# A change to a kernel

A Trainium2 kernel in raw Bass. Each change is traced through the code before it is run; then its result is given, and at the end why.

## The inputs

From the reference program:

~~~python
kernel_name = 'mk_seq_preln_d1_jaxref_r8_92be91'
_drawn_inputs = setup_inputs
def setup_inputs(seed: int=0):
    np.random.seed(seed)
    _w = jnp.asarray
    def _L0_attn_setup():
        import jax, jax.numpy as jnp
        import numpy as np
        B, L, D = (2, 256, 256)
        H, HK = (32, 8)
        HD = D // H
        W = 128
        key = jax.random.key(seed)
        ks = jax.random.split(key, 5)
        s = 1.0 / np.sqrt(D).astype(np.float32)
        return {'x': jax.random.normal(ks[0], (B, L, D), jnp.float32), 'wq': jax.random.normal(ks[1], (D, D), jnp.float32) * s, 'wk': jax.random.normal(ks[2], (D, HK * HD), jnp.float32) * s, 'wv': jax.random.normal(ks[3], (D, HK * HD), jnp.float32) * s, 'wo': jax.random.normal(ks[4], (D, D), jnp.float32) * s}
    _L0_attn_in = _L0_attn_setup()
    def _L0_ffn_setup():
        import jax, jax.numpy as jnp
        import numpy as np
        E, TOPK, H, I, NSH = (8, 2, 256, 640, 2)
        B, S = (2, 128)
        key = jax.random.key(seed)
        ks = jax.random.split(key, 8)
        sc = 0.02
        return {'x': jax.random.normal(ks[0], (B, S, H), dtype=jnp.float32), 'w_router': jax.random.normal(ks[1], (E, H), dtype=jnp.float32), 'wg': jax.random.normal(ks[2], (E, I, H), dtype=jnp.float32) * sc, 'wu': jax.random.normal(ks[3], (E, I, H), dtype=jnp.float32) * sc, 'wd': jax.random.normal(ks[4], (E, H, I), dtype=jnp.float32) * sc, 'sg': jax.random.normal(ks[5], (NSH, I, H), dtype=jnp.float32) * sc, 'su': jax.random.normal(ks[6], (NSH, I, H), dtype=jnp.float32) * sc, 'sd': jax.random.normal(ks[7], (NSH, H, I), dtype=jnp.float32) * sc}
    _L0_ffn_in = _L0_ffn_setup()
    _d = {'L0_attn_x': _L0_attn_in['x'], 'L0_attn_wq': _L0_attn_in['wq'], 'L0_attn_wk': _L0_attn_in['wk'], 'L0_attn_wv': _L0_attn_in['wv'], 'L0_attn_wo': _L0_attn_in['wo'], 'L0_ffn_w_router': _L0_ffn_in['w_router'], 'L0_ffn_wg': _L0_ffn_in['wg'], 'L0_ffn_wu': _L0_ffn_in['wu'], 'L0_ffn_wd': _L0_ffn_in['wd'], 'L0_ffn_sg': _L0_ffn_in['sg'], 'L0_ffn_su': _L0_ffn_in['su'], 'L0_ffn_sd': _L0_ffn_in['sd']}
    _x0 = _d['L0_attn_x']
    _d['L0_attn_x'] = jax.random.normal(jax.random.fold_in(jax.random.key(seed), 1), (2, 1024, 256), dtype=_x0.dtype)
    del _x0
    return _d
def setup_inputs(seed=0):
    import zlib
    import numpy as np
    out = dict(_drawn_inputs(seed))
    spreads = {}
    factors = {'L0_ffn_w_router': 3.41, 'L0_ffn_wg': 2.991, 'L0_ffn_wu': 2.963, 'L0_ffn_wd': 2.961}
    for name, (base, spread) in spreads.items():
        noise = np.random.default_rng([zlib.crc32(name.encode()), seed]).standard_normal(out[name].shape)
        drawn = base * np.exp(spread * noise) if base else spread * noise
        out[name] = jnp.asarray(drawn.astype(out[name].dtype))
    for name, factor in factors.items():
        out[name] = (out[name] * factor).astype(out[name].dtype)
    return out
~~~

## The kernel

This version passes the check below. Parts that the changes do not touch are left out, as marked.

~~~python
from contextlib import ExitStack
import numpy as np
import concourse.bass as bass
from concourse import mybir
P = 128
B, L, D = 2, 1024, 256
T = B * L
NT = T // P
H, KV, HD = 32, 8, 8
REP = H // KV
BAND = 128
E, TOPK, I, NSH = 8, 2, 640, 2
KD = D // P
KI = I // P
NC = 4
CT = T // NC
# ... lines 17 to 22 left out
BOUNDED = 40.0
ROUNDING = 1.02
TWO_ONES = 1.0 + 0x3F80 / 2.0 ** 23
PARTS = 3
# ... lines 27 to 31 left out
HALF = P // 2
assert PAIR_ROWS + FIRST_PART <= HALF
# ... lines 34 to 36 left out
assert KI * D == BW
# ... lines 38 to 50 left out
FIRST = 1
# ... lines 52 to 73 left out
def exponentials():
    plain = iter([(PLAIN, a, kt) for a in range(QP) for kt in plain_of(a)])
    special = {j: (kind, a, None) for kind, where in ((MIXED, MIXED_AT), (MERGED, MERGED_AT)) for a, j in enumerate(where)}
    return [special[j] if j in special else next(plain) for j in range(len(special) + sum(len(plain_of(a)) for a in range(QP)))]
EXPS = exponentials()
# ... lines 79 to 94 left out
def issue_order():
    order = [e for products, _ in TURNS for e in products if isinstance(e, int)]
# ... lines 97 to 99 left out
ISSUE = issue_order()
ISSUE_NO = {e: i for i, e in enumerate(ISSUE)}
def buffers():
    buf = {}
    for i, e in enumerate(ISSUE):
# ... lines 105 to 133 left out
def value_order():
    order = [v for back in range(2) for _, values in TURNS for v in values if len(v) == 2 + back]
    order = [unit(*v[0:2]) for v in order]
    assert sorted(order) == list(range(UNITS))
    return {k: i for i, k in enumerate(order)}
# ... lines 139 to 143 left out
def masks_before(k):
    a, kt = UNIT[k]
    m = 3 + 4 * (a - 1)
    if kt in plain_of(a):
        return None
    if a == 0:
        return {source_of(0): 2, own_of(0): 3}[k]
    return {below_of(a): m + 2, source_of(a): m + 3, own_of(a): m + 4}[k]
STEPS = NSH * KI
XT_BANK = (4, 6, 6, 6)
FIRST_O = (6, 2 * BUF[NEXP - 3])
TURN = {1: -1, 2: 6, 3: 13}
def turned(step, after):
# ... lines 157 to 162 stand in the diff
    k_scr = nc.dram_tensor("k_scr", [PARTS, NG * HD, L], BF16).ap()
    shift_scr = nc.dram_tensor("shift_scr", [NG, SHIFT_ROWS, REP * KT, P], BF16).ap()
    w_scr = nc.dram_tensor("w_scr", [E * BLOCKS, P, 2, BW], F32).ap()
    o_scr = nc.dram_tensor("o_scr", [QC, NG, REP, 2 * HD, CT], F32).ap()
    xn_scr = nc.dram_tensor("xn_scr", [T + P, D], F32).ap()
    ctx = ExitStack()
    with ctx:
        def sb(name, shape, dt=F32):
            return ctx.enter_context(nc.sbuf_tensor(name, shape, dt))[tuple(slice(None) for _ in shape)]
        def sem(name):
            return ctx.enter_context(nc.semaphore(name))
        xres = sb("xres", [P, NT, D])
        ident = sb("ident", [P, P])
# ... lines 176 to 191 left out
        column = sb("column", [P, P])
# ... lines 193 to 206 left out
        before = sb("before", [P, P], BF16)
# ... lines 208 to 215 left out
        def at(name, shape, dt, word):
            return nc.alloc_sbuf_tensor_at(name, shape, dt, offset=start + 4 * word)[tuple(slice(None) for _ in shape)]
# ... lines 218 to 224 left out
        parts = at("parts", [P, 2, 3, PARTS, CT], BF16, 0)
# ... lines 226 to 278 left out
        kst = carve(2 * L // 2).bitcast(BF16).rearrange("p (s k) -> p s k", s=2)
# ... lines 280 to 284 left out
        norm_row = carve(6)
# ... lines 286 to 295 left out
        hidT = x2_words[:, 4 * D:4 * D + 2 * 2 * I].rearrange("p (s w k t) -> p s w k t", s=2, w=2, k=KI)
# ... lines 297 to 300 left out
        ps = ctx.enter_context(nc.psum_tensor("ps", [P, 8, 512], F32))[:, :, :]
# ... lines 302 to 321 left out
        c_xlo, s_hi, s_split, e_xlo, e_hThi, r_pos, r_pos_hot, r_place = (sem(n) for n in (
            "c_xlo", "s_hi", "s_split", "e_xlo", "e_hThi", "r_pos", "r_pos_hot", "r_place"))
        s_gu, s_act, s_hid, s_down, s_out = (sem(n) for n in ("s_gu", "s_act", "s_hid", "s_down", "s_out"))
        e_in = [sem("e_in0"), sem("e_in1")]
        e_tx, e_xT, e_gu, e_act, e_hid, e_th, e_hT, e_mm, e_y = (sem(n) for n in (
            "e_tx", "e_xT", "e_gu", "e_act", "e_hid", "e_th", "e_hT", "e_mm", "e_y"))
# ... lines 328 to 331 left out
        shift_low, shift_high = sem("shift_low"), sem("shift_high")
# ... lines 333 to 337 left out
        a_sq, a_norm, u_norm, u_top, u_root, u_row, u_flag = (sem(n) for n in (
            "a_sq", "a_norm", "u_norm", "u_top", "u_root", "u_row", "u_flag"))
        u_shift, u_step, a_normax = sem("u_shift"), sem("u_step"), sem("a_normax")
# ... lines 341 to 353 left out
        def layernorm(eng, src, dst, base, n0, xn_done, round_, sums=True):
# ... lines 355 to 369 left out
            for t in range(TPC):
                last = nc.vector.tensor_scalar(dst(t), src(t), meanvar[:, t, 0:1], rstd[:, t:t + 1],
                                               ALU.subtract, ALU.mult)
# ... lines 373 to 391 left out
        def store_parts(eng, c):
            b, qc = divmod(c, QC)
            for m in range(3):
# ... lines 395 to 397 left out
                eng.dma_start(rows.rearrange("a r t -> r a t"), parts[0:r, qc, m, :, :]).then_inc(qk_stored[qc], 16)
        @block.sync
        def _(sp):
# ... lines 401 to 404 left out
            for one in (*qk_stored, m_scores, shift_stored, *o_stored, c_proj, c_kept, m_shift, s_hid, s_out, e_xT,
                        e_hid, e_hT, e_y, e_xlo, e_mm, *w_stored, a_vsb, a_normax, c_lsb):
# ... lines 407 to 417 left out
            def load_all_products(n):
                for r in range(PARTS):
                    sp.dma_start(gqst[r * 24:(r + 1) * 24, :, :],
                                 q_scr[:, ds(n, 1)].rearrange("a o d x -> (o d) a x")).then_inc(m_in, 16)
                    sp.dma_start(gkst[r * 24:(r + 1) * 24, :],
                                 k_scr[r, ds(n * HD, HD), :].unsqueeze(1).to_broadcast([HD, PARTS, L])) \
                        .then_inc(m_in, 16)
            def load_stack(n, s):
                for half in range(2):
                    x0, r0 = half * (REP // 2 * L), half * HALF + FIRST_PART
                    for r, m in enumerate(PARTNERS):
# ... lines 429 to 431 left out
                        sp.dma_start(kst[r0:r0 + m * HD, s, :],
                                     k_scr[r, ds(n * HD, HD), :].unsqueeze(1).to_broadcast([HD, m, L])) \
# ... lines 434 to 446 left out
            def load_shift(n, s, landed):
                for half in range(2):
                    r0, n0 = half * HALF + 1, half * (REP // 2 * KT)
# ... lines 450 to 567 left out
        def _(pool):
# ... lines 569 to 578 left out
            for p, rows in enumerate((xn_scr, out)):
                pool.dma_start(rows[T:T + P, :], zero).then_inc(e_added[p], 16)
            step(nc.gpsimd.memset(headsum[:, :, :], 1.0))
            for w, rows in enumerate((REP * HD, HD)):
# ... lines 583 to 599 left out
            nc.gpsimd.iota(column[:, :], [[1, P]], base=0, channel_multiplier=0,
# ... lines 601 to 609 left out
            pool.wait_ge(a_xn, 2)
            step(nc.gpsimd.memset(vaug[:, :, :, :], 0.0))
            nc.gpsimd.memset(vaug[:, :, :, HD:2 * HD], 1.0).then_inc(vaug_ready, 1)
            pool.wait_ge(vaug_ready, 1)
            nc.gpsimd.memset(kst[:, :, :].bitcast(F32), TWO_ONES).then_inc(const, 1)
            pool.wait_ge(qst_zero, 1)
            pool.wait_ge(const, N_CONST)
            for half in range(2):
                pool.dma_start(qst[half * HALF:half * HALF + 1, :, :, :], kst[8 + 2 * half:10 + 2 * half, :, :]) \
                    .then_inc(qst_ones, 16)
            pool.wait_ge(a_xn, NC)
            for side, own in enumerate((True, False)):
                step(nc.gpsimd.memset(keep[:, side, :], 1.0))
# ... lines 623 to 629 stand in the diff
                                         base=(KT - 1) * P, pattern=[[-1, wide]], channel_multiplier=1))
            nc.gpsimd.affine_select(out=bandmask[:, :], in_=bandmask[:, :], compare_op=ALU.is_ge, fill=0.0,
                                    base=BAND - (KT - 1) * P, pattern=[[1, wide]], channel_multiplier=-1) \
                .then_inc(band_ready, 1)
            def keep_part(dst, src, own):
                nc.gpsimd.affine_select(
                    out=dst, in_=src, compare_op=ALU.is_ge if own else ALU.is_gt, fill=0.0, base=0,
                    pattern=[[0, REP], [-1 if own else 1, P]], channel_multiplier=1 if own else -1).then_inc(masked, 1)
            def exp_done(n, e):
                wait_apart(pool, s_free, n * NEXP + (BUFS + e + 1))
            def mask_pair(n, a):
                left, right = slice(0, P), slice(P, QW)
                both, own = prob[:, SLOT[source_of(a)]], prob[:, SLOT[own_of(a)]]
# ... lines 643 to 700 left out
        def _(act):
# ... lines 702 to 705 left out
            def xT1_out(c):
                act.wait_ge(a_tp, c + 1)
                for k in range(KD if c else 1):
                    nc.scalar.copy(x1T[:, c % 2, k, :], ps[:, k, :]).then_inc(a_xT, 1)
            def first_parts(c, between):
# ... lines 711 to 713 left out
                def first(m):
                    act.wait_ge(a_proj, c * 3 + m + 1)
                    nc.scalar.copy(parts[0:rows(m), qc, m, 0, :], ps[0:rows(m), 2 + m, :]).then_inc(a_p0, 1)
                    if m == 2:
                        between()
                    act.wait_ge(a_p0, c * 3 + m + 1)
                    nc.scalar.activation(squares[0:rows(m), qc, m, :], parts[0:rows(m), qc, m, 0, :], ACT.Square) \
                        .then_inc(a_sq, 1)
                def second(m):
                    act.wait_ge(a_rem, c * 3 + m + 1)
                    nc.scalar.copy(parts[0:rows(m), qc, m, 1, :], rem[0:rows(m), qc, m, :]).then_inc(a_p1, 1)
# ... lines 725 to 733 left out
            def values_out(c):
# ... lines 735 to 737 left out
                nc.scalar.copy(vaug[:, b * KV:(b + 1) * KV, qc * TPC:(qc + 1) * TPC, 0:HD],
# ... lines 739 to 741 left out
            for dst, w in ((wq_sb, wq), (wk_sb, wk), (wv_sb, wv), (wo_sb, wo), (wr_sb, wr)):
                act.dma_start(dst, w.rearrange("(k p) n -> p k n", p=P)).then_inc(wq_in if w is wq else w_in, 16)
            root(1)
            xT1_out(0)
            root(2)
            for c in range(NC):
                first_parts(c, (lambda: xT1_out(c + 1)) if c + 1 < NC else (lambda: None))
                if c + 2 < NC:
                    root(c + 3)
                values_out(c)
            act.wait_ge(u_top, 1)
            nc.scalar.activation(norm_row[0:1, 3:4], norm_row[0:1, 2:3], ACT.Sqrt).then_inc(u_root, 1)
            act.wait_ge(const, N_CONST)
# ... lines 755 to 761 stand in the diff
                first = (SLOT[k0] * REP * 2 + side0) * P
                apart_by = (SLOT[k1] * REP * 2 + side1) * P - first
                flat = prob.rearrange("p c h q -> p (c h q)")[:, first:first + 2 * apart_by]
                return flat.rearrange("p (s x) -> p s x", s=2)[:, :, 0:REP * QW] \
                    .rearrange("p s (h y) -> p h s y", y=QW)[:, :, :, 0:P]
            act.sem_inc(p_free, UNITS)
            for n in range(NG):
                for e, (kind, a, kt) in enumerate(EXPS):
                    for k in slots_written(e):
                        back, v = tenant_before(k)
                        act.wait_ge(p_free, n * UNITS + (UNITS * (1 - back) + VALUE_NO[v] + 1))
                    if kind == MERGED:
                        act.wait_ge(merged, n * NMERGE + (2 * a + 2))
# ... lines 775 to 791 left out
            def x2_out(c):
                act.wait_ge(c_tp, c + 1)
                for k in range(KD):
                    nc.scalar.copy(x2T[:, 0, k, ds(c * CT, CT)], ps[:, XT_BANK[c] + k, :]).then_inc(c_xT, 1)
                act.dma_start(xn_scr[ds(c * CT, CT), :].rearrange("(t p) d -> p t d", p=P), xnc if c else xnc_first) \
                    .then_inc(c_kept, 16)
            def shared(c):
                for q in range(STEPS):
# ... lines 800 to 804 left out
                    nc.scalar.copy(hsh[:, q % HR, 0, :], hsf[:, q % 2, :]).then_inc(s_hi, 1)
# ... lines 806 to 816 left out
            def xT_out(j, p):
                act.wait_ge(e_tx, j + 1)
                nc.scalar.copy(xsT[:, p, 0], ps[:, 7, 0:D].rearrange("p (k t) -> p k t", k=KD)).then_inc(e_xT, 1)
            def hT_out(j, p):
                act.wait_ge(e_th, j + 1)
                nc.scalar.copy(hidT[:, p, 0].rearrange("p k t -> p (k t)"),
                               ps[:, 4:6, :].rearrange("p b n -> p (b n)")[:, 0:I]).then_inc(e_hThi, 1)
            def gate(j, p):
                act.wait_ge(e_gu, j + 1)
                nc.scalar.activation(gact[:, p, :], ps[:, 0:3, :].rearrange("p b n -> p (b n)")[:, 0:I], ACT.Silu) \
                    .then_inc(e_act, 1)
            xT_out(0, 0)
            xT_out(1, 1)
            gate(0, 0)
            def pair(i):
                for p in range(2):
                    j = i * 2 + p
                    hT_out(j, p)
                    gate(j + 1, 1 - p)
                    xT_out(j + 2, p)
            act.wait_ge(r_tiles, 5)
# ... lines 838 to 844 stand in the diff
            dve.sem_inc(a_p1, 3)
            dve.sem_inc(acc_free, 2)
            dve.sem_inc(y_free, 1)
            nc.vector.memset(squares[KV * HD:P, :, 2, :], 0.0).then_inc(first_const, 1)
            nc.vector.memset(qst[:, :, :, :].bitcast(F32), 0.0).then_inc(qst_zero, 1)
            def rows_of(c, t):
                return xres[:, c * TPC + t, :]
            def row_stats(c, tiles):
                if 0 in tiles:
                    dve.wait_ge(x_in[c], 16 if c else 32)
                for t in tiles:
                    nc.vector.bn_stats(stats[:, t, :], rows_of(c, t)).then_inc(dve_step, 1)
            def row_variances(c):
# ... lines 858 to 862 left out
            def rows_out(c):
# ... lines 864 to 866 left out
                for t in range(TPC):
                    nc.vector.tensor_scalar(xn1[:, c % 2, t, :], rows_of(c, t), meanvar[:, t, 0:1], rstd[:, t:t + 1],
                                            ALU.subtract, ALU.mult).then_inc(a_xn if t == TPC - 1 else dve_step, 1)
            def last_parts(c, ahead):
                qc = c % QC
                rows = lambda m: P if m < 2 else KV * HD
                def left_over(m):
                    r = rows(m)
                    dve.wait_ge(a_p0, c * 3 + m + 1)
                    nc.vector.tensor_tensor(rem[0:r, qc, m, :], ps[0:r, 2 + m, :], parts[0:r, qc, m, 0, :],
                                            ALU.subtract).then_inc(a_rem, 1)
# ... lines 878 to 881 left out
                def third(m):
                    r = rows(m)
                    dve.wait_ge(a_p1, c * 3 + (m + 1 + 3))
                    nc.vector.tensor_tensor(parts[0:r, qc, m, 2, :], rem[0:r, qc, m, :], parts[0:r, qc, m, 1, :],
                                            ALU.subtract).then_inc(a_p2, 1)
# ... lines 887 to 911 left out
            row_stats(1, range(TPC))
            row_variances(1)
            rows_out(1)
            for c in range(NC):
                last_parts(c, c + 2 < NC)
            dve.wait_ge(a_p2, NC * 3)
            dve.wait_ge(const, N_CONST)
            dve.wait_ge(u_row, 1)
            nc.vector.reduce_max(norm_row[0:1, 0:1], ps[0:1, 7, 0:64], AX)
            nc.vector.reduce_max(norm_row[0:1, 1:2], ps[0:1, 7, 64:96], AX).then_inc(u_step, 1)
            dve.wait_ge(u_step, 1)
            nc.vector.tensor_tensor(norm_row[0:1, 2:3], norm_row[0:1, 0:1], norm_row[0:1, 1:2], ALU.mult) \
                .then_inc(u_step, 1)
# ... lines 925 to 940 stand in the diff
                dve.wait_ge(band_ready, 1)
                with dve.Fori(0, NG) as g:
                    for q in range(REP * KT):
                        wait_apart(dve, m_scores, g * (REP * KT) + (q + 1) + FIRST)
                        w0 = (KT - 1 - q % KT) * P
                        nc.vector.tensor_tensor_reduce(
                            out=maxjunk[:, q % 2, :], in0=ps[:, 2 * (q % 2):2 * (q % 2) + 2, :].rearrange("p b n -> p (b n)"),
                            in1=bandmask[:, w0:w0 + L], scale=1.0, scalar=-3.0e38, op0=ALU.add, op1=ALU.max,
                            accum_out=rowmax[:, q:q + 1]).then_inc(m_free, 1)
                    dve.wait_ge(m_t, g + 1)
                    dve.wait_ge(shift_stored, g * 16 + (32 + FIRST))
                    nc.vector.tensor_scalar(shift[0:REP * KT, 0, :], ps[0:REP * KT, 7, 0:P], -1.0, None, ALU.mult) \
                        .then_inc(m_step, 1)
                    dve.wait_ge(m_step, g + 1)
                    nc.vector.scalar_tensor_tensor(out=shift[0:REP * KT, 1, :], in0=ps[0:REP * KT, 7, 0:P], scalar=-1.0,
                                                   in1=shift[0:REP * KT, 0, :], op0=ALU.mult, op1=ALU.subtract) \
# ... lines 957 to 964 left out
            def merge_pair(g, a):
                sides = slice(0 if a else 1, 2)
                for bank in range(2):
                    if bank == 0:
                        wait_apart(dve, s_ready, g * NEXP + (ISSUE_NO[MERGED_AT[a]] + 1))
                    wait_apart(dve, x_ready, g * NMERGE + (2 * a + bank + 1))
                    into = ps[:, 2 * BUF[MERGED_AT[a]] + bank, :].rearrange("p (h s q) -> p h s q", h=2, s=2)[:, :, sides, :]
                    source = ps[:, X_BANK[a], :].rearrange("p (h s q) -> p h s q", h=2, s=2)[:, :, sides, :]
                    mask = keep[:, sides, :].bitcast(I32).unsqueeze(1).to_broadcast([P, 2, sides.stop - sides.start, P])
                    nc.vector.copy_predicated(into, mask, source).then_inc(merged, 1)
            def split(n, p, into, stored):
# ... lines 976 to 980 left out
                nc.vector.tensor_tensor(lo, raw[:, p, :], hi.bitcast(F32), ALU.subtract).then_inc(w_split, 1)
# ... lines 982 to 1050 left out
            def xT_copy(c):
# ... lines 1052 to 1054 left out
                nc.vector.tensor_tensor(x2T[:, 1, :, ds(c * CT, CT)], turned_rows,
                                        x2T[:, 0, :, ds(c * CT, CT)].bitcast(F32), ALU.subtract).then_inc(c_xlo, 1)
# ... lines 1057 to 1066 left out
                for c in turned(step, 3):
                    normalize(c)
                for c in turned(step, 5):
                    new_rows(c)
                for c in turned(step, 7):
                    xT_copy(c)
                if step == 0:
                    logits_out(0)
                for c in turned(step, 9):
                    logits_out(c)
            def shared(c, between):
                for q in range(STEPS):
                    step = c * STEPS + q
# ... lines 1080 to 1096 stand in the diff
            merge_pair(NG - 1, 2)
            acc_out(NG - 1, 0)
            merge_pair(NG - 1, 3)
            add_first(0)
            add_first(1)
            first_rows()
            acc_out(NG - 1, 1)
            xT_copy(0)
            ahead_of(-1)
            base += NC * C_DVE - TPC
            count = [base]
            def link(ins):
                count[0] += 1
# ... lines 1110 to 1114 left out
            over = lambda v: v.unsqueeze(2).to_broadcast([P, NT, E])
# ... lines 1116 to 1132 left out
            def weigh():
# ... lines 1134 to 1137 left out
                for k, w in enumerate((w1, w2)):
                    link(nc.vector.tensor_copy(w_parts[:, k, 0, :], w))
                    link(nc.vector.tensor_tensor(w_parts[:, k, 1, :], w, w_parts[:, k, 0, :].bitcast(F32), ALU.subtract))
# ... lines 1141 to 1153 left out
            def count_rows_last():
                scan_rows(0, (4, 8))
                link(nc.vector.tensor_tensor(pre, scan[0], total, ALU.subtract))
            def count_tiles_first():
                link(nc.vector.tensor_tensor(cmp[:, 0:NT, :].rearrange("p k e -> p e k"),
                                             scan[0][:, NT - 1].unsqueeze(2).to_broadcast([P, E, NT]),
                                             tile_starts[:, 0:NT].unsqueeze(1).to_broadcast([P, E, NT]), ALU.is_gt))
# ... lines 1161 to 1163 left out
            def count_tiles_last():
# ... lines 1165 to 1171 left out
                link(nc.vector.tensor_tensor(first_slot, ends, ntile, ALU.subtract))
                link(nc.vector.tensor_scalar(first_slot, first_slot, float(P), None, ALU.mult))
            def place():
                rank = ps[:, 6, 0:NT * E].rearrange("p (t e) -> p t e", t=NT)
                link(nc.vector.tensor_tensor(pre, pre, first_slot.unsqueeze(1).to_broadcast([P, NT, E]), ALU.add))
                nc.vector.tensor_tensor(pre, pre, rank, ALU.add).then_inc(r_place, 1)
                dve.wait_ge(r_place, 1)
                for slot, one in ((slot0, first), (slot1, second)):
                    link(nc.vector.tensor_tensor(eq, pre, one, ALU.mult))
                    link(nc.vector.reduce_sum(slot, eq, AX))
            def tiles_first():
                link(nc.vector.tensor_tensor(cmp, ends.unsqueeze(1).to_broadcast([P, NTILE, E]),
                                             steps[:, :].unsqueeze(2).to_broadcast([P, NTILE, E]), ALU.is_le))
                link(nc.vector.reduce_sum(tile_ef[:, :], cmp, AX))
                link(nc.vector.tensor_tensor(tile_first[:, 1:], tile_ef[:, 1:], tile_ef[:, 0:NTILE - 1], ALU.not_equal))
                nc.vector.scalar_tensor_tensor(out=tile_after[:, :], in0=tile_first[:, :], scalar=16.0, in1=adds_before[:, :],
                                               op0=ALU.mult, op1=ALU.add).then_inc(r_tiles, 1)
                link(nc.vector.tensor_scalar(tile_ef[:, :], tile_ef[:, :], float(E - 1), None, ALU.min))
                nc.vector.tensor_scalar(tile_need[:, :], tile_ef[:, :], 1.0, None, ALU.add).then_inc(r_tiles, 1)
                nc.vector.tensor_copy(tile_end[:, :], ends).then_inc(r_tiles, 1)
                link(nc.vector.tensor_scalar(slot_f[:, :], steps[:, :], 2.0, ends[:, E - 1:E], ALU.mult, ALU.is_lt))
                link(nc.vector.reduce_sum(pair_f, slot_f[:, :], AX))
                nc.vector.tensor_scalar(last_pairs[:, :], pair_f, -2.0, None, ALU.add).then_inc(r_tiles, 1)
# ... lines 1195 to 1202 left out
            def slot_rows(k):
                slot, tile_no, hot = (slot0, slot1)[k], wsum, tile_hot[k]
                over_tiles = lambda v, n: v.unsqueeze(2).to_broadcast([P, NT, n])
                link(nc.vector.tensor_copy(slot_no[:, :], slot))
                link(nc.vector.tensor_scalar(slot_no[:, :], slot_no[:, :], P.bit_length() - 1, None, ALU.arith_shift_right))
                link(nc.vector.tensor_copy(tile_no, slot_no[:, :]))
                nc.vector.scalar_tensor_tensor(out=slot, in0=tile_no, scalar=-float(P), in1=slot, op0=ALU.mult, op1=ALU.add) \
                    .then_inc(r_pos, 1)
                link(nc.vector.tensor_tensor(hot[:, :, 1, :], over_tiles(tile_no, NTILE),
                                             steps[:, :].unsqueeze(1).to_broadcast([P, NT, NTILE]), ALU.is_equal))
            def slot_values(k):
                hot = tile_hot[k]
                one = hot[:, :, 1, :].bitcast(F32)
                over_tiles = lambda v, n: v.unsqueeze(2).to_broadcast([P, NT, n])
# ... lines 1217 to 1220 left out
            def place_rows(k):
                dve.wait_ge(r_pos, k + 1)
                nc.vector.tensor_tensor(pos_hot[k], column[:, :].unsqueeze(1).unsqueeze(1).to_broadcast([P, NT // TPC, TPC, P]),
                                        (slot0, slot1)[k].rearrange("p (a t) -> p a t", t=TPC).unsqueeze(3)
                                        .to_broadcast([P, NT // TPC, TPC, P]), ALU.is_equal) \
                    .then_inc(r_pos_hot, 1)
            def slot_table():
                dve.wait_ge(r_table, TOPK)
                link(nc.vector.tensor_copy(slot_w[:, :], ps[:, 6, NTILE:2 * NTILE]))
                link(nc.vector.tensor_tensor(slot_w[:, :], slot_w[:, :], ps[:, 6, 2 * NTILE:3 * NTILE], ALU.add))
                link(nc.vector.tensor_scalar(slot_f[:, :], ps[:, 6, 0:NTILE], 0.0, None, ALU.is_equal))
                link(nc.vector.tensor_tensor(slot_f[:, :], slot_f[:, :], row_no[:, :], ALU.mult))
                link(nc.vector.tensor_tensor(slot_f[:, :], slot_f[:, :], ps[:, 6, 0:NTILE], ALU.add))
                nc.vector.tensor_scalar(slot_to[:, :], slot_f[:, :], float(T), None, ALU.add).then_inc(r_index, 1)
                nc.vector.tensor_scalar(slot_from[:, :], ps[:, 6, 0:NTILE], float(T), None, ALU.add).then_inc(r_index, 1)
            def routing(step):
                if step == 24:
                    score_all()
                    select_first()
                if step == 25:
                    select_second()
                if step == 26:
                    weigh()
                if step == 27:
                    count_rows_first()
                    count_rows_last()
# ... lines 1247 to 1254 stand in the diff
                    slot_rows(0)
                    tiles_last()
                if step == 32:
                    slot_values(0)
                if step == 33:
                    place_rows(0)
                if step == 34:
                    slot_rows(1)
                if step == 35:
# ... lines 1264 to 1271 stand in the diff
                                        ps[:, 0:3, :].rearrange("p b n -> p (b n)")[:, I:2 * I], ALU.mult) \
                    .then_inc(e_hid, 1)
            def xT_low(j, p):
                dve.wait_ge(e_xT, j + 1 + FIRST)
                nc.vector.tensor_tensor(xsT[:, p, 1], ps[:, 7, 0:D].rearrange("p (k t) -> p k t", k=KD),
                                        xsT[:, p, 0].bitcast(F32), ALU.subtract).then_inc(e_xlo, 1)
            def hT_low(j, p):
                dve.wait_ge(e_hThi, j + 1)
                nc.vector.tensor_tensor(hidT[:, p, 1].rearrange("p k t -> p (k t)"),
                                        ps[:, 4:6, :].rearrange("p b n -> p (b n)")[:, 0:I],
                                        hidT[:, p, 0].rearrange("p k t -> p (k t)").bitcast(F32), ALU.subtract) \
                    .then_inc(e_hT, 1)
            def y_out(j, p):
                dve.wait_ge(e_mm, j + 1 + FIRST)
                wait_apart(dve, y_free, j + 1)
                nc.vector.tensor_scalar(ysb[:, p, :], ps[:, 6, 0:D], slot_w[:, ds(j, 1)], None, ALU.mult).then_inc(e_y, 1)
            for c in range(NC):
                shared(c, routing)
            xT_low(1, 1)
            up(0, 0)
            def routed_pair(i):
                for p in range(2):
                    j = i * 2 + p
                    hT_low(j, p)
                    xT_low(j + 2, p)
                    up(j + 1, 1 - p)
                    y_out(j, p)
            j = for_pairs(dve, 1, routed_pair) * 2 + 2
# ... lines 1300 to 1306 stand in the diff
            def transpose_x(c):
                pe.wait_ge(a_xn, c + 1)
                for k in range(KD):
                    for t in range(TPC):
                        last = nc.tensor.transpose(ps[:, k, t * P:(t + 1) * P], xn1[:, c % 2, t, k * P:(k + 1) * P],
                                                   ident[:, :])
                last.then_inc(a_tp, 1)
            def idle_turns(bank, n):
                for _ in range(n):
                    nc.tensor.transpose(ps[:, bank, 0:P], ident[:, :], ident[:, :])
            pe.wait_ge(ident_ready, 1)
            idle_turns(7, 30)
            transpose_x(0)
# ... lines 1320 to 1349 left out
                    last.then_inc(a_norm, 1)
                if c < NC - 1:
                    value_rows(range(TPC)).then_inc(a_v, 1)
                    squared_norms()
                else:
                    value_rows(range(TPC // 2))
                    squared_norms()
                    value_rows(range(TPC // 2, TPC)).then_inc(a_v, 1)
            pe.wait_ge(u_norm, 1)
            nc.tensor.transpose(ps[0:1, 7, 0:96], norm[0:96, :], ident[0:96, 0:96]).then_inc(u_row, 1)
            pe.wait_ge(u_flag, 2)
            pe.wait_ge(ones_ready, 1)
            nc.tensor.matmul(ps[:, 7, 128:129], ones_row[0:1, :], norm_row[0:1, 5:6], start=True, stop=True) \
# ... lines 1363 to 1370 stand in the diff
                        for qt in range(KT):
                            q = h * KT + qt
                            pe.wait_ge(m_free, n * (REP * KT) + (q + 1))
                            for half in range(2):
                                last = nc.tensor.matmul(ps[:, 2 * (q % 2) + half, :], gqst[0:ROWS, h, qt * P:(qt + 1) * P],
                                                        gkst[0:ROWS, half * 512:(half + 1) * 512], start=True, stop=True)
                            last.then_inc(m_scores, 1)
                    pe.wait_ge(m_free, n * (REP * KT) + (REP * KT + 2))
                    pe.wait_ge(m_shift, n + FIRST)
                    nc.tensor.transpose(ps[0:REP * KT, 7, 0:P], rowmax[:, :], ident[:, :]).then_inc(m_t, 1)
                pe.wait_ge(m_shift, NG + FIRST)
                pe.wait_ge(shift_in, 64)
            def score(s, bank, half, place, qt, tiles, kt):
                r0 = half * HALF
                return nc.tensor.matmul(
                    ps[:, bank, :].rearrange("p (h q) -> p h q", h=2)[:, :, place * P:(place + tiles) * P],
                    kst[r0:r0 + HALF, s, kt * P:(kt + 1) * P], qst[r0:r0 + HALF, s, :, qt * P:(qt + tiles) * P],
# ... lines 1388 to 1445 left out
                products_of(n, s, turn, t, after)
                values_of(n, s, turn, t, before)
            def group(n, s, turn):
                for t in range(1, len(TURNS)):
                    turn_of(n, s, turn, t, True, True)
                turn_of(n + 1, 1 - s, turn + s, 0, True, True)
            pe.wait_ge(qst_ones, 32)
            for i in range(AHEAD):
                kind, _, kt = EXPS[ISSUE[i]]
                assert kind == PLAIN
                pe.wait_ge(shift_low, 1 if kt < KT // 2 else 2)
                pe.wait_ge(shift_high, 1 if kt < KT // 2 else 2)
                scores(0, 0, 0, i)
# ... lines 1459 to 1466 stand in the diff
            group(NG - 2, 0, NG // 2 - 1)
            def project(c, tiles):
                for t in tiles:
                    bank = 6 + t // 2 if c else FIRST_O[t // 2]
                    for k in range(KD):
                        last = nc.tensor.matmul(ps[:, bank, t % 2 * D:(t % 2 + 1) * D],
                                                numer[:, k, t * P:(t + 1) * P], wo_sb[:, k, :],
                                                start=(k == 0), stop=(k == KD - 1))
                    if t % 2:
                        last.then_inc(c_proj, 1)
            LAST_MERGE = max(t for t, (products, _) in enumerate(TURNS) if (QP - 1, 1) in products)
            last = (NG - 1, 1, NG // 2 - 1)
            for t in range(1, LAST_MERGE + 2):
# ... lines 1480 to 1524 left out
            def shared_up(c, q):
                pe.wait_ge(s_hid, c * STEPS + max(q - 1, 0) + FIRST)
                for half in range(2):
                    o = half * I + (q % KI) * P
                    for w, v in UP_PRODUCTS:
                        if q == 0 and half == 0 and v:
                            pe.wait_ge(c_xlo, c + 1)
                        for k in range(KD):
                            last = nc.tensor.matmul(ps[:, 2 * (q % 2) + half, :], wr_all[:, q // KI, k, w, o:o + P],
# ... lines 1534 to 1536 left out
            def shared_down(c, q):
# ... lines 1538 to 1540 left out
                o = (q % KI) * D
                for t in range(TPC):
                    for w, v in PRODUCTS:
                        last = nc.tensor.matmul(ps[:, 4 + t // 2, t % 2 * D:(t % 2 + 1) * D],
                                                hsh[:, q % HR, v, t * P:(t + 1) * P], wr_all[:, q // KI, 2, w, o:o + D],
# ... lines 1546 to 1559 left out
            def slot_tile(j):
                return pe.value_load(tile_slot[0:1, ds(j, 1)], min_val=0, max_val=WSLOTS - 1)
            def routed_up_first(j, p, slot, later=True):
                pe.wait_ge(e_xlo, j + 1 + FIRST)
                if later:
                    pe.wait_ge(e_act, j)
                routed_up(p, slot, PIECES[0:1])
            def routed_up(p, slot, pieces):
                for n0, n in pieces:
                    for k in range(KD):
                        for w, v in PRODUCTS:
                            last = nc.tensor.matmul(ps[:, n0 // 512, 0:n], xsT[:, p, v, k, :],
                                                    wr_all[:, ds(slot, 1), k, w, n0:n0 + n].rearrange("p o n -> p (o n)"),
                                                    start=(k == 0 and w + v == 0),
                                                    stop=(k == KD - 1 and (w, v) == PRODUCTS[-1]))
                return last
            def routed_hT(j, p):
                pe.wait_ge(e_hid, j + 1 + FIRST)
                pe.wait_ge(e_hT, j + FIRST)
                for k in range(KI):
# ... lines 1580 to 1589 stand in the diff
                                                start=(k == 0 and w + v == 0),
                                                stop=(k == KI - 1 and (w, v) == PRODUCTS[-1]))
                last.then_inc(e_mm, 1)
            def routed_rest(j, p, slot_next, half_next, between=lambda: None):
                routed_hT(j, p)
                slot_next = slot_next()
                routed_up(1 - p, slot_next, PIECES[1:2])
                loaded = between()
                routed_up(1 - p, slot_next, PIECES[2:]).then_inc(e_gu, 1)
                if half_next is not None:
                    routed_xT(j + 2, p, half_next)
                return slot_next, loaded
            def shared(c):
                pe.wait_ge(c_xT, (c + 1) * KD)
                for q in range(STEPS):
# ... lines 1605 to 1615 left out
                    if step in TABLE_STEPS:
                        slot_products(TABLE_STEPS.index(step))
# ... lines 1618 to 1632 left out
            slot = slot_tile(0)
            routed_up_first(0, 0, slot, later=False)
            routed_up(0, slot, PIECES[1:]).then_inc(e_gu, 1)
            routed_up_first(1, 1, slot_tile(1))
            def pair_of_tiles(i):
                j = i * 2
                slot_1, (slot_0, slot_2) = routed_rest(j, 0, lambda: slot_tile(j + 1), i + 1,
                                                       lambda: (slot_tile(j), slot_tile(j + 2)))
                routed_down(j, 0, slot_0)
                routed_up_first(j + 2, 0, slot_2)
                _, slot_3 = routed_rest(j + 1, 1, lambda: slot_2, i + 1, lambda: slot_tile(j + 3))
                routed_down(j + 1, 1, slot_1)
                routed_up_first(j + 3, 1, slot_3)
            pe.wait_ge(s_out, NC * TPC + FIRST)
            j = for_pairs(pe, 1, pair_of_tiles, True) * 2 + 2
# ... lines 1648 to 1654 stand in the diff
    from concourse.bass_utils import run_bass_kernel_spmd
    def expert_layout(gate, up, down):
        n = gate.shape[0]
        g = gate.transpose(0, 2, 1).reshape(n, KD, P, 1, I)
        u = up.transpose(0, 2, 1).reshape(n, KD, P, 1, I)
        gu = np.concatenate([g, u], axis=3).reshape(n, KD, P, BW)
        d = down.transpose(0, 2, 1).reshape(n, KI, P, D).transpose(0, 2, 1, 3).reshape(n, 1, P, BW)
        return np.concatenate([gu, d], axis=1).reshape(n * BLOCKS, P, BW)
    a = {k[3:]: np.asarray(v) for k, v in inputs.items()}
    arrays = {
        "x": a["attn_x"].reshape(T, D),
        "wq": a["attn_wq"].reshape(D, KV, REP, HD).transpose(0, 1, 3, 2).reshape(D, D),
         "wk": a["attn_wk"], "wv": a["attn_wv"], "wo": a["attn_wo"],
# ... lines 1668 to 1678 left out
~~~

## The check

Each version is built for the chip and then run in the instruction-level simulator with its race detector on. The run must end, and the outputs must be finite and agree with the reference within bounds. A version can fail by a data race, a semaphore race, a deadlock, NaN or inf, wrong values, a read of memory that it has not written, or a refusal by the build. The simulator fills memory that was never written with NaN and refuses most reads of bytes that still belong to an earlier tile.

## Change 1, to the kernel above

~~~diff
--- before.py
+++ after.py
@@ -157,6 +157,7 @@
     return [c for c, x in TURN.items() if step == x + after]
 EXP_STEP, RANK_STEP, TABLE_STEPS = 23, 27, (36, 37)
 HOT = 3
+LAST_PARTS = ((0, 2), (2, KI))
 CONST_ROW = ((0, 0, L // 2), (0, L // 2, L), (1, 0, L))
 def build(nc, x, wq, wk, wv, wo, wr, wexp, wsh, out):
     q_scr = nc.dram_tensor("q_scr", [PARTS, NG, HD, REP * L], BF16).ap()
@@ -623,7 +624,7 @@
                 nc.gpsimd.affine_select(out=keep[:, side, :], in_=keep[:, side, :], compare_op=ALU.is_ge if own else ALU.is_gt, fill=0.0,
                                         base=0, pattern=[[-1 if own else 1, P]], channel_multiplier=1 if own else -1) \
                     .then_inc(keep_ready, 1)
-            pool.wait_ge(shift_low, 3)
+            pool.wait_ge(shift_low, 4)
             wide = (2 * KT - 1) * P
             step(nc.gpsimd.memset(bandmask[:, :], MASKED))
             step(nc.gpsimd.affine_select(out=bandmask[:, :], in_=bandmask[:, :], compare_op=ALU.is_gt, fill=0.0,
@@ -755,7 +756,7 @@
             act.wait_ge(ones_ready, 1)
             nc.scalar.activation(exp_of_one[0:1, :], ones_row[0:1, 0:1], ACT.Exp)
             act.wait_ge(u_shift, 1)
-            for s, k0, k1 in CONST_ROW:
+            for s, k0, k1 in CONST_ROW[0:2]:
                 nc.scalar.copy(kst[HALF:HALF + 1, s, k0:k1], ps[HALF:HALF + 1, 7, 128:129].to_broadcast([1, k1 - k0])) \
                     .then_inc(shift_high, 1)
             def probs_of(k0, side0, k1, side1):
@@ -838,7 +839,10 @@
             j = for_pairs(act, 1, pair) * 2 + 2
             hT_out(j, 0)
             gate(j + 1, 1)
-            hT_out(j + 1, 1)
+            act.wait_ge(e_th, j + 2)
+            for k0, k1 in LAST_PARTS:
+                nc.scalar.copy(hidT[:, 1, 0, k0:k1].rearrange("p k t -> p (k t)"),
+                               ps[:, 4:6, :].rearrange("p b n -> p (b n)")[:, k0 * P:k1 * P]).then_inc(e_hThi, 1)
         @block.vector
         def _(dve):
             dve.sem_inc(m_free, 2)
@@ -925,16 +929,20 @@
             dve.wait_ge(u_step, 2)
             nc.vector.tensor_scalar(norm_row[0:1, 2:3], norm_row[0:1, 2:3], SCALE * SCALE * ROUNDING, 1e30,
                                     ALU.mult, ALU.min).then_inc(u_top, 1)
-            dve.wait_ge(u_root, 1)
-            nc.vector.tensor_scalar(norm_row[0:1, 4:5], norm_row[0:1, 3:4], BOUNDED, None, ALU.is_le).then_inc(u_step, 1)
+            dve.wait_ge(u_top, 1)
+            nc.vector.tensor_scalar(norm_row[0:1, 4:5], norm_row[0:1, 2:3], BOUNDED * BOUNDED, None, ALU.is_le).then_inc(u_step, 1)
             dve.wait_ge(u_step, 3)
             nc.vector.tensor_scalar(flag[0:1, :], norm_row[0:1, 4:5], -1.0, 1.0, ALU.mult, ALU.add).then_inc(u_flag, 1)
+            dve.wait_ge(u_root, 1)
             nc.vector.scalar_tensor_tensor(out=norm_row[0:1, 5:6], in0=norm_row[0:1, 3:4], scalar=-1.0 / SCALE,
                                            in1=norm_row[0:1, 4:5], op0=ALU.mult, op1=ALU.mult).then_inc(u_flag, 1)
             dve.wait_ge(u_shift, 1)
             for s, k0, k1 in CONST_ROW:
                 nc.vector.tensor_copy(kst[0:1, s, k0:k1], ps[0:1, 7, 128:129].to_broadcast([1, k1 - k0])) \
                     .then_inc(shift_low, 1)
+            s, k0, k1 = CONST_ROW[2]
+            nc.vector.tensor_copy(kst[HALF:HALF + 1, s, k0:k1], ps[HALF:HALF + 1, 7, 128:129].to_broadcast([1, k1 - k0])) \
+                .then_inc(shift_low, 1)
             base = NC * A_DVE
             dve.wait_ge(u_flag, 2)
             with dve.If(dve.value_load(flag[0:1, 0:1], min_val=0, max_val=1) > 0):
@@ -1080,17 +1088,21 @@
                     dve.wait_ge(s_act, step + 1)
                     nc.vector.tensor_tensor(hsf[:, q % 2, :], gsh[:, q % 2, :], ps[:, 2 * (q % 2) + 1, :], ALU.mult) \
                         .then_inc(s_hid, 1)
+                    between(step)
                     dve.wait_ge(s_hi, step + 1)
                     nc.vector.tensor_tensor(hsh[:, q % HR, 1, :], hsf[:, q % 2, :], hsh[:, q % HR, 0, :].bitcast(F32),
                                             ALU.subtract).then_inc(s_split, 1)
                     ahead_of(step)
-                    between(step)
+                    if step == TABLE_STEPS[-1]:
+                        slot_table()
                 if c == NC - 1:
                     xT_low(0, 0)
                 dve.wait_ge(s_down, c + 1)
                 for t in range(TPC):
                     nc.vector.tensor_tensor(x_rows(c, t), x_rows(c, t), ps[:, 4 + t // 2, t % 2 * D:(t % 2 + 1) * D],
                                             ALU.add).then_inc(s_out, 1)
+                if c == NC - 2:
+                    tiles_first()
             merge_pair(NG - 1, 1)
             invert(0, INVERT - 1)
             normalize(0)
@@ -1247,8 +1259,6 @@
                 if step == 28:
                     count_tiles_first()
                     count_tiles_last()
-                if step == 29:
-                    tiles_first()
                 if step == 30:
                     place()
                 if step == 31:
@@ -1264,8 +1274,6 @@
                     slot_values(1)
                 if step == 36:
                     place_rows(1)
-                if step == 37:
-                    slot_table()
             def up(j, p):
                 dve.wait_ge(e_act, j + 1)
                 nc.vector.tensor_tensor(hid[:, p, :], gact[:, p, :],
@@ -1300,7 +1308,12 @@
             hT_low(j, 0)
             up(j + 1, 1)
             y_out(j, 0)
-            hT_low(j + 1, 1)
+            for i, (k0, k1) in enumerate(LAST_PARTS):
+                dve.wait_ge(e_hThi, j + 2 + i)
+                nc.vector.tensor_tensor(hidT[:, 1, 1, k0:k1].rearrange("p k t -> p (k t)"),
+                                        ps[:, 4:6, :].rearrange("p b n -> p (b n)")[:, k0 * P:k1 * P],
+                                        hidT[:, 1, 0, k0:k1].rearrange("p k t -> p (k t)").bitcast(F32), ALU.subtract) \
+                    .then_inc(e_hT, 1)
             y_out(j + 1, 1)
         @block.tensor
         def _(pe):
@@ -1363,8 +1376,8 @@
                 .then_inc(u_shift, 1)
             pe.wait_ge(a_p2, NC * 3)
             with pe.If(pe.value_load(flag[0:1, 0:1], min_val=0, max_val=1) > 0):
-                pe.wait_ge(shift_low, 3)
-                pe.wait_ge(shift_high, 3)
+                pe.wait_ge(shift_low, 4)
+                pe.wait_ge(shift_high, 2)
                 with pe.Fori(0, NG) as n:
                     pe.wait_ge(m_in, n * STACK_IN + STACK_IN)
                     for h in range(REP):
@@ -1459,8 +1472,7 @@
             pe.wait_ge(shift_low, 2)
             pe.wait_ge(shift_high, 2)
             turn_of(0, 0, 0, 0, False, True)
-            pe.wait_ge(shift_low, 3)
-            pe.wait_ge(shift_high, 3)
+            pe.wait_ge(shift_low, 4)
             with pe.Fori(0, NG // 2 - 1) as it:
                 group(it * 2, 0, it)
                 group(it * 2 + 1, 1, it)
@@ -1580,10 +1592,12 @@
                     last = nc.tensor.transpose(ps[:, 4 + k // 4, k % 4 * P:(k % 4 + 1) * P],
                                                hid[:, p, k * P:(k + 1) * P], ident[:, :])
                 last.then_inc(e_th, 1)
-            def routed_down(j, p, slot):
-                pe.wait_ge(e_hT, j + 1 + FIRST)
+            def routed_down(j, p, slot, parts=((0, KI),)):
                 pe.wait_ge(e_y, j + FIRST)
+                starts = {k0: i for i, (k0, _) in enumerate(parts)}
                 for k in range(KI):
+                    if k in starts:
+                        pe.wait_ge(e_hT, j + (starts[k] + 1 + FIRST))
                     for w, v in PRODUCTS:
                         last = nc.tensor.matmul(ps[:, 6, 0:D], hidT[:, p, v, k, :],
                                                 wr_all[:, ds(slot, 1), 2, w, k * D:(k + 1) * D].rearrange("p o n -> p (o n)"),
@@ -1648,7 +1662,7 @@
             slot_1, slot_0 = routed_rest(j, 0, lambda: slot_tile(j + 1), None, lambda: slot_tile(j))
             routed_down(j, 0, slot_0)
             routed_hT(j + 1, 1)
-            routed_down(j + 1, 1, slot_1)
+            routed_down(j + 1, 1, slot_1, LAST_PARTS)
 _OUT = ((B, L, D), "float32")
 def kernel(**inputs):
     import concourse.bacc as bacc
~~~

### Trace

1. Hunks in order.
- `LAST_PARTS = ((0, 2), (2, KI))`, a new constant, KI=5.
- Pool's `shift_low` wait goes 3→4.
- ACT writes only `CONST_ROW[0:2]` of `kst` row HALF, on `shift_high`.
- ACT's last tile: `hT_out` becomes two copies out of banks 4–5 into `hidT[:,1,0]`, two `e_hThi` increments.
- DVE: the flag comes from `norm_row[2:3]` against BOUNDED²; the `u_root` wait moves down; a fourth copy fills `kst[HALF,1,0:L]` on `shift_low`.
- DVE `shared`: `between(step)` moves before the `s_hi` wait; `slot_table` is called at step 37 directly; `tiles_first` follows chunk 2.
- DVE's last `hT_low` becomes two parts.
- PE: `shift_low` 4, `shift_high` 2; `routed_down` gets `parts`.

2. Do the shift counts agree? DVE: three `shift_low` increments over `CONST_ROW`, plus one: 4. ACT: `CONST_ROW[0:2]`, two `shift_high`. PE in the If waits 4 and 2; the AHEAD scores wait 1 or 2 on each; before the loop 2 and 2, then `pe.wait_ge(shift_low, 4)`. Rows for s=0 are row 0 by DVE increments 1–2 and row 64 by ACT increments 1–2. Rows for s=1 are both DVE's, increments 3 and 4. Every printed wait is reachable and covers what it must. Whether an omitted line waits for `shift_high` 3 cannot be seen; the printed ones are all changed.

3. Is the fourth copy legal and ordered? It reads `ps[64:65,7,128:129]` as fp32 and writes `kst` at partition 64; PSUM to SBUF on VectorE, both starts at quadrant 2. The source is written over all partitions by the `u_shift` matmul, and DVE has waited `u_shift`. The earlier whole-`kst` memset is ordered by `dve.wait_ge(const, N_CONST)`. DVE and ACT write different halves s, so the bytes are disjoint. Could PE overwrite bank 7 first? In the If branch PE waits for 4. In the other branch the AHEAD scores and `turn_of(0, 0, 0, 0, ...)` run after counts of 1 or 2, with their banks in omitted lines; old copies 3 of both engines had no order against the AHEAD scores either. No printed line puts a bank-7 write there.

4. Can that copy meet ACT's copies in bank 7? Both now read partition 64, word 128. The Trainium skill's PSUM page says two engines reading one bank and quadrant at once raise a collision, reads against reads included. Nothing orders ACT's two row-64 copies with DVE's fourth. By time: DVE first does 512, 512 and 1024 elements at 0.96 GHz, over 2.1 µs; ACT's two 512-element copies take about 1.2 µs, both starting after `u_shift`. They normally miss each other, but no semaphore says so. It stays open as a hardware hazard; neither read changes data.

5. Flag: `u_top` is incremented by DVE's own min instruction, and `dve.wait_ge(u_top, 1)` covers the read of word 2. ACT only reads word 2 and writes word 3; DVE writes word 4. √v ≤ 40 equals v ≤ 1600 apart from rounding at the border. `u_step` reaches 3 before `flag`; the product into word 5 waits `u_root` for word 3 and has `u_step` 3 for word 4. `u_flag` still reaches 2 only after word 5. PE waits 2 before its matmul. ACT's root does not depend on the flag, so no cycle.

6. Can moving `between` deadlock? STEPS=10, so steps are 0–39. Old order: product, `s_hi` wait, split, ahead, routing. New: product, routing, `s_hi` wait, split, ahead. A cycle needs routing(step) to wait for PE or ACT work that itself waits for `s_split` of that same step. Step 24 needs ACT's exp at step 23: earlier than split 24. Rank is made at PE step 27 and read in `place` at step 30, by which time splits to 29 are issued. The step whose wait covers it lies in omitted lines. `place_rows(0)` at 33 and `place_rows(1)` at 36 wait only `r_pos`, DVE's own. The one printed routing wait for a step's own PE products is `dve.wait_ge(r_table, TOPK)`, produced at PE step 37, and that call stays after split 37. So that one was held back.

7. Does the `link` count survive? `ahead_of` uses `turned(step, after)`; the largest printed is 13+9=22, and `routing` starts at 24. At no step do both act, so swapping them leaves the issue order of their `dve_step` increments as it was. `tiles_first`: chunk 2 is steps 20–29, so it now runs after split 29 and the four `s_out` adds, before step 30. The adds increment `s_out`, not `dve_step`. Sequence 28, tiles, 30 is kept, and `count_tiles_last` still supplies `ends`. `r_tiles` increments keep their order: 4 here, a later one in `tiles_last`. `s_down` 3 needs only splits to 29, already issued, so the placement cannot block.

8. Is the split still ordered behind `hsf`? `s_hi` step+1 follows ACT's copy of that `hsf`, which needs `s_hid`; the wait remains directly before the split.

9. Last tile, J=j+1. ACT has raised `e_hThi` J times for tiles 0..J-1, then J+1 and J+2. DVE waits `j + 2 + i` = J+1, J+2. `e_hT` starts at FIRST=1; after J tiles it is J+1. PE's `routed_down(J)` has starts {0:0, 2:1}, waits J+2 at k=0 and J+3 at k=2. These match the DVE parts. For default parts the wait is j+1+FIRST, unchanged. PE k=0,1 reads only part 0's hi and lo bytes; hi reaches PE through DVE's wait on ACT. Shapes: part 0 is 256 columns, part 1 is 384, columns 256–639 over banks 4 and 5, as the flattened view before. `e_th` J+1 equals `j + 2`. Accumulation flags and bank 6 are unchanged; `e_y` is waited first.

10. Is there a bank conflict there? After ACT's part 0, DVE reads bank 4 columns 0–255 while ACT reads bank 4 columns 256–511: same bank, all quadrants, unordered, and likely simultaneous. The PSUM page says this collides on the chip and gives wrong data. No byte is written by either side, though, so a detector of conflicting accesses has a read against a read; a detector that counts bank reads would object here for certain. The printed code does not settle which.

11. Weighing. Counts, waits and values close. The riskiest new access is DVE's part-0 read of bank 4 beside ACT's part-1 read; for data it is closed by `dve.wait_ge(e_hThi, j + 2 + i)`, and as a read-read pair it changes no bytes. The forecast is a pass, with a PSUM bank conflict as the leading alternative and an omitted wait on `shift_high` behind it.

Verdict before the run: it passes the check (chance of passing: 73 in 100).

### Result

The version failed with a data race.

~~~text
PsumBankConflict: PSUM bank conflict (core 0): Activation READ(ps) and the earlier DVE READ(ps) both use PSUM bank 7, partitions 64-95, and nothing orders them: the earlier instruction is DVE instruction #99 and engine Activation is only synchronized with DVE instructions through #95.
Prior Instruction I-3576 : DVE TensorCopy out=[dt.bfloat16@arena_50_set+3882240:[[59904, 1], [1, 1024]]] in=[dt.float32@ps_set+265856:[[4096, 1], [0, 1024]]]  update:S[shift_low]++1
Current Instruction I-1559 : ACT TensorCopy wait:S[u_shift]>=1 out=[dt.bfloat16@arena_50_set+3881216:[[59904, 1], [1, 512]]] in=[dt.float32@ps_set+265856:[[4096, 1], [0, 512]]]  update:S[shift_high]++1
~~~

## Trying a fix

Step 4 found it: DVE I-3576 is the fourth copy, ACT I-1559 the first `shift_high` copy, both in bank 7, partitions 64-95. A DVE wait for both ACT copies orders them. Step 10's bank 4 overlap is the same slip; `LAST_PARTS` should split at the bank boundary.

~~~diff
--- before.py
+++ after.py
@@ -158,5 +158,5 @@
 EXP_STEP, RANK_STEP, TABLE_STEPS = 23, 27, (36, 37)
 HOT = 3
-LAST_PARTS = ((0, 2), (2, KI))
+LAST_PARTS = ((0, 4), (4, KI))
 CONST_ROW = ((0, 0, L // 2), (0, L // 2, L), (1, 0, L))
 def build(nc, x, wq, wk, wv, wo, wr, wexp, wsh, out):
@@ -941,4 +941,5 @@
                 nc.vector.tensor_copy(kst[0:1, s, k0:k1], ps[0:1, 7, 128:129].to_broadcast([1, k1 - k0])) \
                     .then_inc(shift_low, 1)
+            dve.wait_ge(shift_high, 2)
             s, k0, k1 = CONST_ROW[2]
             nc.vector.tensor_copy(kst[HALF:HALF + 1, s, k0:k1], ps[HALF:HALF + 1, 7, 128:129].to_broadcast([1, k1 - k0])) \
~~~

ACT raises `shift_high` twice after `u_shift` without needing the fourth copy, so the wait adds no cycle and puts both reads first. With the split at 4, part 0 lies in bank 4 and part 1 in bank 5; counts stay the same and PE waits at k=0 and k=4. The remaining risk is the moved `between(step)`: it may have lost an ordering with ACT in omitted lines. A pass is more likely than not. Chance of passing: 80 in 100.

The patched version passed the check.

The run confirms that the patched version passes; it was not run on a chip. The patch cures the fault: `dve.wait_ge(shift_high, 2)` puts DVE's fourth copy behind both ACT copies. The bank 4 hunk was not tested alone. By the code, each last part now has its own bank, but PE's k=0 waits for four blocks instead of two.

## Why change 1 failed

The rule comes from the Trainium skill's PSUM page: two engines on one bank and quadrant need an order, read against read included. Before the change, DVE read bank 7 at partition 0 and ACT at partition 64, so different quadrants kept them apart. Harm on a chip is possible but unproven: an overlap raises a collision error, and colliding readers mostly get wrong data.

The trace in hindsight. Step 4 found the exact pair and wrote "Nothing orders ACT's two row-64 copies with DVE's fourth", then let it go on a time estimate and "neither read changes data". Step 10 repeated this for bank 4: "No byte is written by either side". Both set aside the page that they cite, which says colliding readers mostly get wrong data. An estimate of 2.1 against 1.2 µs supplies no order, so it could not close the race. Nor is "They normally miss each other" sound: the message calls DVE's fourth copy the earlier read, ahead of ACT's first copy. The estimate leaves out ACT's `ACT.Exp` activation, which stands after `ACT.Sqrt` and before the copies. By the Trainium skill's page "ScalarE: Activation LUTs" these two functions need different table sets, so a table load of about 2.7 µs falls between them.

Step 11 names only bank 4 in its weighing and leaves out bank 7, the pair that the message reports. It also called bank 4 closed for data by `dve.wait_ge(e_hThi, j + 2 + i)`, but that wait puts DVE's part 0 only behind ACT's part 0, in no order with ACT's part 1. That is a real unordered pair too, though no message reports it. The patched version removes it with `LAST_PARTS = ((0, 4), (4, KI))`: 4 blocks of 128 columns fill the 512 of bank 4, and the last block lies in bank 5.

To carry over. When a change moves a PSUM access to another engine or splits one so that two engines work on a bank, compare bank and 32-partition quadrant. Where both match, demand an order, by one semaphore or a chain of them, reads against reads included, or move one access to another bank or quadrant; estimated timing does not supply an order.
